# DLRM tower kernel: a four-slot ring for the hot tables with separate semaphores for ids and rows, layer work interleaved with transposes, and the last tile's tail split between the Scalar and Vector engines

A Trainium2 kernel in raw Bass, reviewed for correctness before it was run.

## The reference

~~~python
import numpy as np
import jax
import jax.numpy as jnp
def _softmax(x, axis=-1):
    return jax.nn.softmax(x, axis=axis)
def _gelu(x):
    return jax.nn.gelu(x, approximate=True)
def _silu(x):
    return jax.nn.silu(x)
def _sigmoid(x):
    return jax.nn.sigmoid(x)
def _layernorm(x, axis=-1, eps=1e-05):
    m = jnp.mean(x, axis=axis, keepdims=True)
    v = jnp.var(x, axis=axis, keepdims=True)
    return (x - m) / jnp.sqrt(v + eps)
def _scatter_add(tgt, idx, src, axis=0):
    return tgt.at[idx].add(src)
def _segment_sum(src, seg, n):
    return jax.ops.segment_sum(src, seg, n)
kernel_name = 'mk_dlrm_tower_d1_rec_r8_4ba464'
def setup_inputs(seed: int=0):
    np.random.seed(seed)
    _w = jnp.asarray
    def _rec_inputs():
        import jax
        import jax.numpy as jnp
        _tk = jax.random.key(seed)
        ids = jnp.stack([jax.random.randint(jax.random.fold_in(_tk, 200 + f), (512,), 0, v, jnp.int32) for f, v in enumerate([125000, 1000, 1250, 1250, 1250, 1000, 1250, 1000, 1250, 1000, 12500, 12500, 1000, 12500, 1250, 1250, 12500, 12500, 1000, 1250, 12500, 1250, 12500, 12500, 1000, 1000])], axis=1)
        tbl_0 = 0.05 * jax.random.normal(jax.random.fold_in(_tk, 500 + 0), (125000, 128), jnp.float32)
        tbl_1 = 0.05 * jax.random.normal(jax.random.fold_in(_tk, 500 + 1), (1000, 128), jnp.float32)
        tbl_2 = 0.05 * jax.random.normal(jax.random.fold_in(_tk, 500 + 2), (1250, 128), jnp.float32)
        tbl_3 = 0.05 * jax.random.normal(jax.random.fold_in(_tk, 500 + 3), (1250, 128), jnp.float32)
        tbl_4 = 0.05 * jax.random.normal(jax.random.fold_in(_tk, 500 + 4), (1250, 128), jnp.float32)
        tbl_5 = 0.05 * jax.random.normal(jax.random.fold_in(_tk, 500 + 5), (1000, 128), jnp.float32)
        tbl_6 = 0.05 * jax.random.normal(jax.random.fold_in(_tk, 500 + 6), (1250, 128), jnp.float32)
        tbl_7 = 0.05 * jax.random.normal(jax.random.fold_in(_tk, 500 + 7), (1000, 128), jnp.float32)
        tbl_8 = 0.05 * jax.random.normal(jax.random.fold_in(_tk, 500 + 8), (1250, 128), jnp.float32)
        tbl_9 = 0.05 * jax.random.normal(jax.random.fold_in(_tk, 500 + 9), (1000, 128), jnp.float32)
        tbl_10 = 0.05 * jax.random.normal(jax.random.fold_in(_tk, 500 + 10), (12500, 128), jnp.float32)
        tbl_11 = 0.05 * jax.random.normal(jax.random.fold_in(_tk, 500 + 11), (12500, 128), jnp.float32)
        tbl_12 = 0.05 * jax.random.normal(jax.random.fold_in(_tk, 500 + 12), (1000, 128), jnp.float32)
        tbl_13 = 0.05 * jax.random.normal(jax.random.fold_in(_tk, 500 + 13), (12500, 128), jnp.float32)
        tbl_14 = 0.05 * jax.random.normal(jax.random.fold_in(_tk, 500 + 14), (1250, 128), jnp.float32)
        tbl_15 = 0.05 * jax.random.normal(jax.random.fold_in(_tk, 500 + 15), (1250, 128), jnp.float32)
        tbl_16 = 0.05 * jax.random.normal(jax.random.fold_in(_tk, 500 + 16), (12500, 128), jnp.float32)
        tbl_17 = 0.05 * jax.random.normal(jax.random.fold_in(_tk, 500 + 17), (12500, 128), jnp.float32)
        tbl_18 = 0.05 * jax.random.normal(jax.random.fold_in(_tk, 500 + 18), (1000, 128), jnp.float32)
        tbl_19 = 0.05 * jax.random.normal(jax.random.fold_in(_tk, 500 + 19), (1250, 128), jnp.float32)
        tbl_20 = 0.05 * jax.random.normal(jax.random.fold_in(_tk, 500 + 20), (12500, 128), jnp.float32)
        tbl_21 = 0.05 * jax.random.normal(jax.random.fold_in(_tk, 500 + 21), (1250, 128), jnp.float32)
        tbl_22 = 0.05 * jax.random.normal(jax.random.fold_in(_tk, 500 + 22), (12500, 128), jnp.float32)
        tbl_23 = 0.05 * jax.random.normal(jax.random.fold_in(_tk, 500 + 23), (12500, 128), jnp.float32)
        tbl_24 = 0.05 * jax.random.normal(jax.random.fold_in(_tk, 500 + 24), (1000, 128), jnp.float32)
        tbl_25 = 0.05 * jax.random.normal(jax.random.fold_in(_tk, 500 + 25), (1000, 128), jnp.float32)
        _rk = jax.random.fold_in(_tk, 7)
        r_dense_x = -0.000514642 + 1.00011 * jax.random.normal(jax.random.fold_in(_rk, 101), (512, 128), jnp.float32)
        W_top1 = 0.0456912 * jax.random.normal(jax.random.fold_in(_tk, 801), (479, 512), jnp.float32)
        W_top2 = 0.0441942 * jax.random.normal(jax.random.fold_in(_tk, 802), (512, 256), jnp.float32)
        W_top3 = 0.0625 * jax.random.normal(jax.random.fold_in(_tk, 803), (256, 1), jnp.float32)
        b_top1 = jnp.zeros((512,), jnp.float32)
        b_top2 = jnp.zeros((256,), jnp.float32)
        return (r_dense_x, ids, tbl_0, tbl_1, tbl_2, tbl_3, tbl_4, tbl_5, tbl_6, tbl_7, tbl_8, tbl_9, tbl_10, tbl_11, tbl_12, tbl_13, tbl_14, tbl_15, tbl_16, tbl_17, tbl_18, tbl_19, tbl_20, tbl_21, tbl_22, tbl_23, tbl_24, tbl_25, W_top1, b_top1, W_top2, b_top2, W_top3)
    r_dense_x, ids, tbl_0, tbl_1, tbl_2, tbl_3, tbl_4, tbl_5, tbl_6, tbl_7, tbl_8, tbl_9, tbl_10, tbl_11, tbl_12, tbl_13, tbl_14, tbl_15, tbl_16, tbl_17, tbl_18, tbl_19, tbl_20, tbl_21, tbl_22, tbl_23, tbl_24, tbl_25, W_top1, b_top1, W_top2, b_top2, W_top3 = _rec_inputs()
    def _L0_rec_setup():
        import jax, jax.numpy as jnp
        import numpy as np
        F = 26
        D = 128
        B = 2048
        _TRIU_I, _TRIU_J = np.triu_indices(F + 1, k=1)
        _TRIU_I = jnp.asarray(_TRIU_I)
        _TRIU_J = jnp.asarray(_TRIU_J)
        key = jax.random.key(seed)
        k1, k2 = jax.random.split(key)
        sparse_x = jax.random.normal(k1, (B, F, D), dtype=jnp.float32)
        dense_x = jax.random.normal(k2, (B, D), dtype=jnp.float32)
        return {'sparse_x': sparse_x, 'dense_x': dense_x}
    _L0_rec_all = _L0_rec_setup()
    _L0_rec_in = {k: v for k, v in _L0_rec_all.items() if k in ()}
    del _L0_rec_all
    return {'r_dense_x': r_dense_x, 'ids': ids, 'tbl_0': tbl_0, 'tbl_1': tbl_1, 'tbl_2': tbl_2, 'tbl_3': tbl_3, 'tbl_4': tbl_4, 'tbl_5': tbl_5, 'tbl_6': tbl_6, 'tbl_7': tbl_7, 'tbl_8': tbl_8, 'tbl_9': tbl_9, 'tbl_10': tbl_10, 'tbl_11': tbl_11, 'tbl_12': tbl_12, 'tbl_13': tbl_13, 'tbl_14': tbl_14, 'tbl_15': tbl_15, 'tbl_16': tbl_16, 'tbl_17': tbl_17, 'tbl_18': tbl_18, 'tbl_19': tbl_19, 'tbl_20': tbl_20, 'tbl_21': tbl_21, 'tbl_22': tbl_22, 'tbl_23': tbl_23, 'tbl_24': tbl_24, 'tbl_25': tbl_25, 'W_top1': W_top1, 'b_top1': b_top1, 'W_top2': W_top2, 'b_top2': b_top2, 'W_top3': W_top3}
def reference(r_dense_x, ids, tbl_0, tbl_1, tbl_2, tbl_3, tbl_4, tbl_5, tbl_6, tbl_7, tbl_8, tbl_9, tbl_10, tbl_11, tbl_12, tbl_13, tbl_14, tbl_15, tbl_16, tbl_17, tbl_18, tbl_19, tbl_20, tbl_21, tbl_22, tbl_23, tbl_24, tbl_25, W_top1, b_top1, W_top2, b_top2, W_top3):
    import jax
    import jax.numpy as jnp
    def _L0_rec_ref(sparse_x, dense_x):
        import jax, jax.numpy as jnp
        import numpy as np
        F = 26
        D = 128
        B = 2048
        _TRIU_I, _TRIU_J = np.triu_indices(F + 1, k=1)
        _TRIU_I = jnp.asarray(_TRIU_I)
        _TRIU_J = jnp.asarray(_TRIU_J)
        combined = jnp.concatenate([sparse_x, dense_x[:, None, :]], axis=1)
        interact = jnp.einsum('bfd,bgd->bfg', combined, combined)
        return interact[:, _TRIU_I, _TRIU_J]
    e = jnp.stack([tbl_0[ids[:, 0]], tbl_1[ids[:, 1]], tbl_2[ids[:, 2]], tbl_3[ids[:, 3]], tbl_4[ids[:, 4]], tbl_5[ids[:, 5]], tbl_6[ids[:, 6]], tbl_7[ids[:, 7]], tbl_8[ids[:, 8]], tbl_9[ids[:, 9]], tbl_10[ids[:, 10]], tbl_11[ids[:, 11]], tbl_12[ids[:, 12]], tbl_13[ids[:, 13]], tbl_14[ids[:, 14]], tbl_15[ids[:, 15]], tbl_16[ids[:, 16]], tbl_17[ids[:, 17]], tbl_18[ids[:, 18]], tbl_19[ids[:, 19]], tbl_20[ids[:, 20]], tbl_21[ids[:, 21]], tbl_22[ids[:, 22]], tbl_23[ids[:, 23]], tbl_24[ids[:, 24]], tbl_25[ids[:, 25]]], axis=1)
    z = _L0_rec_ref(e, r_dense_x)
    z = z.reshape(z.shape[0], -1)
    h = jnp.concatenate([z, r_dense_x], axis=1)
    h = jnp.maximum(h @ W_top1 + b_top1, 0.0)
    h = jnp.maximum(h @ W_top2 + b_top2, 0.0)
    y = h @ W_top3
    return y
_drawn_inputs = setup_inputs
def setup_inputs(seed=0):
    import zlib
    import numpy as np
    out = dict(_drawn_inputs(seed))
    spreads = {'b_top1': (0.0, 0.1), 'b_top2': (0.0, 0.1)}
    factors = {}
    for name, (base, spread) in spreads.items():
        noise = np.random.default_rng([zlib.crc32(name.encode()), seed]).standard_normal(out[name].shape)
        drawn = base * np.exp(spread * noise) if base else spread * noise
        out[name] = jnp.asarray(drawn.astype(out[name].dtype))
    for name, factor in factors.items():
        out[name] = (out[name] * factor).astype(out[name].dtype)
    return out
~~~

## The kernel before

This version passed the check below.

~~~python
from contextlib import ExitStack
import concourse.bass as bass
from concourse import mybir
F32 = mybir.dt.float32
F16 = mybir.dt.float16
BF16 = mybir.dt.bfloat16
U32 = mybir.dt.uint32
I32 = mybir.dt.int32
ALU = mybir.AluOpType
ACT = mybir.ActivationFunctionType
P = 128
BATCH = 512
D = 128
TILES = BATCH // P
NTAB = 26
NVEC = NTAB + 1
SLOTS = 32
PART_COLS = 7
QUAD = 4
NCOL = NVEC - 1
HALF = 64
H1, H2 = 512, 256
HC1, HC2 = H1 // P, H2 // P
BANK = 512
HOT = [1, 5, 7, 9, 12, 18, 24]
HOT_PARTS = 125
COLD = [f for f in range(NTAB) if f not in HOT]
GROUP = 4
SLOT_FIELD = [NTAB] + COLD + HOT
TURNED = 1 + len(COLD)
GROUPS = [list(range(a, min(a + GROUP, TURNED))) for a in range(0, TURNED, GROUP)]
NG = len(GROUPS)
PART_RANGE = [(1 + PART_COLS * s, min(NVEC, 1 + PART_COLS * (s + 1))) for s in range(4)]
def build(nc, x, ids, ids_t, tables, w1_pairs, w1_dense, b1, w2, b2, w3, out):
    hot_rows = [tables[f].shape[0] // HOT_PARTS for f in HOT]
    max_chunks = max(hot_rows)
    n_hot = len(HOT)
    with ExitStack() as ctx:
        def sb(name, shape, dt):
            return ctx.enter_context(nc.sbuf_tensor(name, shape, dt))
        def psum(name, shape, dt=F32):
            return ctx.enter_context(nc.psum_tensor(name, shape, dt))
        def sem(name):
            return ctx.enter_context(nc.semaphore(name))
        idx = sb("idx", [P, TILES, NTAB], U32)
        rows = sb("rows", [P, TILES, TURNED, D], F32)
        ident = sb("ident", [P, P], F32)
        XT = sb("XT", [P, BATCH, SLOTS], F32)
        denseT = sb("denseT", [P, BATCH], F32)
        PAIRS = sb("PAIRS", [P, PART_COLS, BATCH], F32)
        W1P = sb("W1P", [P, PART_COLS, H1], F32)
        W1D = sb("W1D", [P, H1], F32)
        W2 = sb("W2", [P, HC1, H2], F32)
        W3 = sb("W3", [P, HC2], F32)
        B1 = sb("B1", [P, HC1], F32)
        B2 = sb("B2", [P, HC2], F32)
        h1 = sb("h1", [P, 2, HC1, P], F32)
        h2 = sb("h2", [P, 2, HC2, P], F32)
        y = sb("y", [1, BATCH], F32)
        hot_tab = [sb(f"hot_tab{i}", [P, max_chunks * D], F32) for i in range(2)]
        hot_rest = [sb(f"hot_rest{i}", [P, max_chunks * D], F32) for i in range(2)]
        hot_low = [sb(f"hot_low{i}", [P, max_chunks * D], BF16) for i in range(2)]
        hot_ids = [sb(f"hot_ids{i}", [P, BATCH], I32) for i in range(2)]
        hot_idsf = sb("hot_idsf", [P, BATCH], F16)
        onehot = [sb(f"onehot{i}", [P, max_chunks, BATCH], BF16) for i in range(2)]
        row_no_i = {n: sb(f"row_no_i{n}", [P, n], I32) for n in sorted(set(hot_rows))}
        row_no = {n: sb(f"row_no{n}", [P, n], F32) for n in sorted(set(hot_rows))}
        turn_ps = [psum(f"turn_ps{i}", [P, BANK]) for i in range(2)]
        gram_ps = psum("gram_ps", [P, 4, BANK])
        h1_ps = psum("h1_ps", [P, HC1, P])
        h2_ps = psum("h2_ps", [P, BANK])
        idx_in = sem("idx_in")
        dense_in = sem("dense_in")
        w1_in = sem("w1_in")
        w2_in = sem("w2_in")
        bias_in = sem("bias_in")
        hot_in = [sem(f"hot_in{i}") for i in range(2)]
        gathered = [sem(f"gathered{g}") for g in range(NG)]
        ident_zero = sem("ident_zero")
        ident_ready = sem("ident_ready")
        iota_ready = sem("iota_ready")
        row_no_ready = sem("row_no_ready")
        cleared = sem("cleared")
        rest_ready = sem("rest_ready")
        low_ready = sem("low_ready")
        idsf_ready = sem("idsf_ready")
        onehot_ready = sem("onehot_ready")
        turned = sem("turned")
        turn_read = {"act": sem("turn_read_act"), "dve": sem("turn_read_dve")}
        gram_ready = sem("gram_ready")
        pairs_act = sem("pairs_act")
        pairs_dve = sem("pairs_dve")
        h1_sum = sem("h1_sum")
        h1_ready = sem("h1_ready")
        h2_sum = sem("h2_sum")
        h2_ready = sem("h2_ready")
        y_sum = sem("y_sum")
        y_ready = sem("y_ready")
        stored = sem("stored")
        block = ctx.enter_context(nc.Block())
        early = [("turn", 0, g) for g in range(NG)] + [("turn", 1, g) for g in range(NG)]
        fills = []
        for n in range(n_hot):
            fills.append(("hot", n))
            if n >= 1 and n - 1 < len(early):
                fills.append(early[n - 1])
        done_early = max(0, n_hot - 1)
        before_gram = [[] for _ in range(TILES)]
        before_gram[0] = early[done_early:NG]
        next_tile = [[] for _ in range(TILES)]
        next_tile[0] = early[max(done_early, NG):]
        for t in range(1, TILES - 1):
            next_tile[t] = [("turn", t + 1, g) for g in range(NG)]
        fills += before_gram[0]
        for t in range(TILES):
            fills += next_tile[t]
        fill_no = {item: i for i, item in enumerate(fills)}
        n_first = len(fills) - sum(len(later) for later in next_tile)
        reader = ["act"] * n_first + ["dve"] * (len(fills) - n_first)
        def wait_emptied(eng, upto):
            for who in ("act", "dve"):
                count = reader[:upto + 1].count(who)
                if count:
                    eng.wait_ge(turn_read[who], count)
        def fills_for_tile(t):
            return max(fill_no[i] for i in [("hot", n) for n in range(n_hot)] + [("turn", t, g) for g in range(NG)])
        def gather_count(g):
            return sum(1 for s in GROUPS[g] if s > 0)
        @block.sync
        def _(sp):
            sp.dma_start(idx[:], ids.bitcast(U32).rearrange("(t p) f -> p t f", p=P)).then_inc(idx_in, 16)
            def load_hot(n):
                if n >= 2:
                    sp.wait_ge(turned, fill_no[("hot", n - 2)] + 1)
                f, c = HOT[n], hot_rows[n]
                sp.dma_start(hot_tab[n % 2][0:HOT_PARTS, 0:c * D],
                             tables[f].rearrange("(p c) d -> p (c d)", c=c)).then_inc(hot_in[n % 2], 16)
                sp.dma_start(hot_ids[n % 2][:], ids_t[f:f + 1, :].broadcast_to([P, BATCH])).then_inc(hot_in[n % 2], 16)
            load_hot(0)
            load_hot(1)
            sp.dma_start(rows[:, :, 0, :], x.rearrange("(t p) d -> p t d", p=P)).then_inc(dense_in, 16)
            load_hot(2)
            sp.dma_start(W1P[:], w1_pairs).then_inc(w1_in, 16)
            sp.dma_start(W1D[:], w1_dense).then_inc(w1_in, 16)
            sp.dma_start(W2[:], w2.rearrange("(c p) n -> p c n", p=P)).then_inc(w2_in, 16)
            with nc.allow_non_contiguous_dma(reason="a few hundred words of biases and W_top3"):
                sp.dma_start(W3[:], w3.rearrange("(c p) n -> p (c n)", p=P)).then_inc(w2_in, 16)
                sp.dma_start(B1[:], b1.rearrange("(c p) -> p c", p=P)).then_inc(bias_in, 16)
                sp.dma_start(B2[:], b2.rearrange("(c p) -> p c", p=P)).then_inc(bias_in, 16)
            for n in range(3, n_hot):
                load_hot(n)
            sp.wait_ge(y_ready, TILES)
            sp.dma_start(out.rearrange("b o -> o b"), y[:]).then_inc(stored, 16)
            sp.wait_ge(stored, 16)
        @block.gpsimd
        def _(pool):
            pool.wait_ge(ident_zero, 1)
            pool.affine_select(out=ident[:], in_=ident[:], compare_op=ALU.not_equal, fill=1.0, base=0,
                               pattern=[[-1, P]], channel_multiplier=1).then_inc(ident_ready, 1)
            for n in sorted(row_no_i):
                pool.iota(row_no_i[n][:], pattern=[[1, n]], base=0, channel_multiplier=n).then_inc(iota_ready, 1)
            pool.wait_ge(idx_in, 16)
            for t in range(TILES):
                for g in range(NG):
                    if t:
                        pool.wait_ge(gathered[g], 16 * gather_count(g) * t)
                    for s in GROUPS[g]:
                        if s:
                            f = SLOT_FIELD[s]
                            pool.indirect_dma_start(
                                rows[:, t, s, :], None, tables[f],
                                bass.IndirectOffsetOnAxis(ap=idx[:, t, f:f + 1], axis=0)).then_inc(gathered[g], 16)
        def empty_bank(eng, copy, i):
            eng.wait_ge(turned, i + 1)
            ps = turn_ps[i % 2]
            item = fills[i]
            if item[0] == "hot":
                copy(XT[:, :, TURNED + item[1]], ps[:]).then_inc(turn_read[reader[i]], 1)
                return
            _, t, g = item
            s0, n = GROUPS[g][0], len(GROUPS[g])
            here = slice(t * P, (t + 1) * P)
            if s0 == 0:
                copy(denseT[:, here], ps[:, 0:P])
            copy(XT[:, here, s0:s0 + n].rearrange("d s f -> d f s"),
                 ps[:, 0:n * P].rearrange("d (f s) -> d f s", f=n)).then_inc(turn_read[reader[i]], 1)
        def move_pairs(eng, copy, t, half, quads, done):
            eng.wait_ge(gram_ready, 2 * t + half + 1)
            for j in quads:
                for s in range(4):
                    lo, hi = PART_RANGE[s]
                    src = gram_ps[32 * j:32 * j + 32, :, 0:QUAD * QUAD * NCOL] \
                        .rearrange("a k (q n) -> a k q n", q=QUAD)[:, :, :, j * NCOL + lo - 1:j * NCOL + hi - 1]
                    b0 = t * P + half * HALF
                    dst = PAIRS[32 * s:32 * s + 32, 0:hi - lo, b0:b0 + HALF] \
                        .rearrange("a n (k q j) -> a k q j n", q=QUAD, j=QUAD)[:, :, :, j, :]
                    last = copy(dst, src)
            last.then_inc(done, 1)
        @block.scalar
        def _(act):
            def copy(dst, src):
                return nc.scalar.copy(dst, src)
            def relu1(t, n):
                act.wait_ge(h1_sum, t + 1)
                nc.scalar.activation(h1[:, t % 2, n, :], h1_ps[:, n, :], ACT.Relu,
                                     bias=B1[:, n:n + 1]).then_inc(h1_ready, 1)
            def relu2(t):
                for n in range(HC2):
                    act.wait_ge(h2_sum, t + 1)
                    nc.scalar.activation(h2[:, t % 2, n, :], h2_ps[:, n * P:(n + 1) * P], ACT.Relu,
                                         bias=B2[:, n:n + 1]).then_inc(h2_ready, 1)
                act.wait_ge(y_sum, t + 1)
                copy(y[0:1, t * P:(t + 1) * P], h2_ps[0:1, H2:H2 + P]).then_inc(y_ready, 1)
            for i in range(n_first):
                empty_bank(act, copy, i)
            act.wait_ge(bias_in, 32)
            for t in range(TILES):
                move_pairs(act, copy, t, 0, (0, 1), pairs_act)
                if t:
                    for n in range(HC1):
                        relu1(t - 1, n)
                move_pairs(act, copy, t, 1, (0, 1), pairs_act)
                if t:
                    relu2(t - 1)
            for n in range(HC1):
                relu1(TILES - 1, n)
            relu2(TILES - 1)
        @block.vector
        def _(dve):
            def copy(dst, src):
                return nc.vector.tensor_copy(dst, src)
            nc.vector.memset(ident[:], 0.0).then_inc(ident_zero, 1)
            nc.vector.memset(XT[:, :, NVEC:SLOTS], 0.0).then_inc(cleared, 1)
            lo, hi = PART_RANGE[3]
            nc.vector.memset(PAIRS[96:128, hi - lo:PART_COLS, :], 0.0).then_inc(cleared, 1)
            for k, n in enumerate(sorted(row_no_i)):
                dve.wait_ge(iota_ready, k + 1)
                copy(row_no[n][:], row_no_i[n][:]).then_inc(row_no_ready, 1)
            dve.wait_ge(row_no_ready, len(row_no))
            for n in range(n_hot):
                b, c = n % 2, hot_rows[n]
                part = slice(0, HOT_PARTS)
                dve.wait_ge(hot_in[b], 32 * (n // 2 + 1))
                if n >= 2:
                    dve.wait_ge(turned, fill_no[("hot", n - 2)] + 1)
                if n >= 1:
                    dve.wait_ge(onehot_ready, sum(hot_rows[:n]))
                copy(hot_idsf[:], hot_ids[b][:]).then_inc(idsf_ready, 1)
                high = hot_tab[b][part, 0:c * D].bitcast(BF16)[:, 1::2]
                nc.vector.tensor_tensor(hot_rest[b][part, 0:c * D], hot_tab[b][part, 0:c * D], high,
                                        ALU.subtract).then_inc(rest_ready, 1)
                dve.wait_ge(idsf_ready, n + 1)
                for k in range(c):
                    nc.vector.tensor_scalar(onehot[b][part, k, :], hot_idsf[part, :], row_no[c][part, k:k + 1], None,
                                            ALU.is_equal).then_inc(onehot_ready, 1)
                dve.wait_ge(rest_ready, n + 1)
                mid = hot_rest[b][part, 0:c * D].bitcast(BF16)[:, 1::2]
                nc.vector.tensor_tensor(hot_low[b][part, 0:c * D], hot_rest[b][part, 0:c * D], mid,
                                        ALU.subtract).then_inc(low_ready, 1)
            for t in range(TILES):
                move_pairs(dve, copy, t, 0, (2, 3), pairs_dve)
                if t == 0:
                    for item in next_tile[0]:
                        empty_bank(dve, copy, fill_no[item])
                move_pairs(dve, copy, t, 1, (2, 3), pairs_dve)
                if t:
                    for item in next_tile[t]:
                        empty_bank(dve, copy, fill_no[item])
        @block.tensor
        def _(pe):
            pe.wait_ge(ident_ready, 1)
            def bank_free(i):
                if i >= 2:
                    wait_emptied(pe, i - 2)
            def fill(item):
                i = fill_no[item]
                ps = turn_ps[i % 2]
                bank_free(i)
                if item[0] == "hot":
                    n = item[1]
                    b, c = n % 2, hot_rows[n]
                    part = slice(0, HOT_PARTS)
                    words = [hot_tab[b][part, 0:c * D].bitcast(BF16), hot_rest[b][part, 0:c * D].bitcast(BF16)]
                    pe.wait_ge(rest_ready, n + 1)
                    for which in range(3):
                        if which == 2:
                            pe.wait_ge(low_ready, n + 1)
                        for k in range(c):
                            if which == 0:
                                pe.wait_ge(onehot_ready, sum(hot_rows[:n]) + k + 1)
                            if which < 2:
                                w = words[which][:, 2 * k * D + 1:2 * (k + 1) * D:2]
                            else:
                                w = hot_low[b][part, k * D:(k + 1) * D]
                            last = nc.tensor.matmul(ps[:], w, onehot[b][part, k, :],
                                                    start=(which == 0 and k == 0), stop=(which == 2 and k == c - 1))
                    last.then_inc(turned, 1)
                    return
                _, t, g = item
                if gather_count(g):
                    pe.wait_ge(gathered[g], 16 * gather_count(g) * (t + 1))
                if GROUPS[g][0] == 0:
                    pe.wait_ge(dense_in, 16)
                for k, s in enumerate(GROUPS[g]):
                    last = nc.tensor.transpose(ps[:, k * P:(k + 1) * P], rows[:, t, s, :], ident[:])
                last.then_inc(turned, 1)
            def gram(t, half):
                wait_emptied(pe, fills_for_tile(t))
                b = 2 * t + half
                if b:
                    pe.wait_ge(pairs_act, b)
                    pe.wait_ge(pairs_dve, b)
                for q in range(HALF // QUAD):
                    s0 = t * P + half * HALF + q * QUAD
                    four = XT[:, s0:s0 + QUAD, :]
                    o = (q % QUAD) * QUAD * NCOL
                    last = nc.tensor.matmul(gram_ps[:, q // QUAD, o:o + QUAD * NCOL],
                                            four.rearrange("d s f -> d (s f)"), four[:, :, 1:NVEC],
                                            start=True, stop=True)
                last.then_inc(gram_ready, 1)
            def layer1(t, s0, ns, final):
                here = slice(t * P + s0, t * P + s0 + ns)
                if t and s0 == 0:
                    pe.wait_ge(h1_ready, HC1 * t)
                for n in range(HC1):
                    hid = slice(n * P, (n + 1) * P)
                    o = h1_ps[:, n, s0:s0 + ns]
                    nc.tensor.matmul(o, W1D[:, hid], denseT[:, here], start=True, stop=False)
                    for k in range(PART_COLS):
                        last = nc.tensor.matmul(o, W1P[:, k, hid], PAIRS[:, k, here], start=False,
                                                stop=(k == PART_COLS - 1))
                if final:
                    last.then_inc(h1_sum, 1)
            def layer23(t):
                if t:
                    pe.wait_ge(y_ready, t)
                for n in range(HC2):
                    for k in range(HC1):
                        if n == 0:
                            pe.wait_ge(h1_ready, HC1 * t + k + 1)
                        last = nc.tensor.matmul(h2_ps[:, n * P:(n + 1) * P], W2[:, k, n * P:(n + 1) * P],
                                                h1[:, t % 2, k, :], start=(k == 0), stop=(k == HC1 - 1))
                last.then_inc(h2_sum, 1)
                pe.wait_ge(h2_ready, HC2 * (t + 1))
                for k in range(HC2):
                    last = nc.tensor.matmul(h2_ps[0:1, H2:H2 + P], W3[:, k:k + 1], h2[:, t % 2, k, :],
                                            start=(k == 0), stop=(k == HC2 - 1))
                last.then_inc(y_sum, 1)
            for item in fills[:n_first]:
                fill(item)
            pe.wait_ge(cleared, 2)
            pe.wait_ge(w1_in, 32)
            pe.wait_ge(w2_in, 32)
            for t in range(TILES):
                gram(t, 0)
                if t:
                    pe.wait_ge(pairs_act, 2 * t)
                    layer1(t - 1, 0, P, True)
                else:
                    for item in next_tile[0]:
                        fill(item)
                gram(t, 1)
                if t:
                    for item in next_tile[t]:
                        fill(item)
                    layer23(t - 1)
            t = TILES - 1
            pe.wait_ge(pairs_act, 2 * t + 1)
            pe.wait_ge(pairs_dve, 2 * t + 1)
            layer1(t, 0, HALF, False)
            pe.wait_ge(pairs_act, 2 * t + 2)
            pe.wait_ge(pairs_dve, 2 * t + 2)
            layer1(t, HALF, HALF, True)
            layer23(t)
def pair_rows():
    rows = []
    slot = {f: s for s, f in enumerate(SLOT_FIELD)}
    n = 0
    for i in range(NVEC):
        for j in range(i + 1, NVEC):
            a, g = sorted((slot[i], slot[j]))
            s, k = divmod(g - 1, PART_COLS)
            rows.append((32 * s + a, k, n))
            n += 1
    return rows, n
def kernel(**inputs):
    import numpy as _np
    import concourse.bacc as _bacc
    from concourse import mybir as _mybir
    from concourse.bass_utils import run_bass_kernel_spmd as _run
    nc = _bacc.Bacc("TRN2", target_bir_lowering=False, num_devices=1)
    arrays, args = {}, {}
    def give(name, a):
        a = _np.ascontiguousarray(a)
        arrays[f"in_{name}_dram"] = a
        args[name] = nc.dram_tensor(f"in_{name}_dram", a.shape, _mybir.dt.from_np(a.dtype), kind="ExternalInput").ap()
        return args[name]
    x = give("r_dense_x", inputs["r_dense_x"])
    ids = give("ids", inputs["ids"])
    ids_t = give("ids_t", _np.asarray(inputs["ids"]).T)
    tables = [give(f"tbl_{f}", inputs[f"tbl_{f}"]) for f in range(NTAB)]
    w1 = _np.asarray(inputs["W_top1"])
    where, n_pairs = pair_rows()
    p, k, r = (_np.array(c) for c in zip(*where))
    w1_pairs = _np.zeros((P, PART_COLS, H1), w1.dtype)
    w1_pairs[p, k] = w1[r]
    w1p = give("w1_pairs", w1_pairs)
    w1d = give("w1_dense", w1[n_pairs:])
    b1 = give("b_top1", inputs["b_top1"])
    w2 = give("W_top2", inputs["W_top2"])
    b2 = give("b_top2", inputs["b_top2"])
    w3 = give("W_top3", inputs["W_top3"])
    out = nc.dram_tensor("out_0_dram", (BATCH, 1), _mybir.dt.float32, kind="ExternalOutput").ap()
    build(nc, x, ids, ids_t, tables, w1p, w1d, b1, w2, b2, w3, out)
    r = _run(nc, [arrays], core_ids=[0])
    return r.results[0]["out_0_dram"]
~~~

## The change

The change prefetches hot tables deeper, with four slots of table rows and ids, and lets the one-hot build start as soon as the ids arrive. On the tensor engine, layer 1 of the previous tile is interleaved with the next tile's transposes, and layer 3 moves one step later so that the engine does not wait on the ReLU. For the last tile, the hidden outputs spread over PSUM banks that have become idle, so the Scalar and Vector engines can each apply part of the bias and ReLU while later matmuls run.

~~~diff
--- before.py
+++ after.py
@@ -21,8 +21,10 @@
 HALF = 64
 H1, H2 = 512, 256
 HC1, HC2 = H1 // P, H2 // P
 BANK = 512
+AMONG = 3
+RING = 4
 HOT = [1, 5, 7, 9, 12, 18, 24]
 HOT_PARTS = 125
 COLD = [f for f in range(NTAB) if f not in HOT]
 GROUP = 4
@@ -56,12 +58,12 @@
         B2 = sb("B2", [P, HC2], F32)
         h1 = sb("h1", [P, 2, HC1, P], F32)
         h2 = sb("h2", [P, 2, HC2, P], F32)
         y = sb("y", [1, BATCH], F32)
-        hot_tab = [sb(f"hot_tab{i}", [P, max_chunks * D], F32) for i in range(2)]
+        hot_tab = [sb(f"hot_tab{i}", [P, max_chunks * D], F32) for i in range(RING)]
         hot_rest = [sb(f"hot_rest{i}", [P, max_chunks * D], F32) for i in range(2)]
         hot_low = [sb(f"hot_low{i}", [P, max_chunks * D], BF16) for i in range(2)]
-        hot_ids = [sb(f"hot_ids{i}", [P, BATCH], I32) for i in range(2)]
+        hot_ids = [sb(f"hot_ids{i}", [P, BATCH], I32) for i in range(RING)]
         hot_idsf = sb("hot_idsf", [P, BATCH], F16)
         onehot = [sb(f"onehot{i}", [P, max_chunks, BATCH], BF16) for i in range(2)]
         row_no_i = {n: sb(f"row_no_i{n}", [P, n], I32) for n in sorted(set(hot_rows))}
         row_no = {n: sb(f"row_no{n}", [P, n], F32) for n in sorted(set(hot_rows))}
@@ -73,9 +75,10 @@
         dense_in = sem("dense_in")
         w1_in = sem("w1_in")
         w2_in = sem("w2_in")
         bias_in = sem("bias_in")
-        hot_in = [sem(f"hot_in{i}") for i in range(2)]
+        hot_in = [sem(f"hot_in{i}") for i in range(RING)]
+        ids_in = [sem(f"ids_in{i}") for i in range(RING)]
         gathered = [sem(f"gathered{g}") for g in range(NG)]
         ident_zero = sem("ident_zero")
         ident_ready = sem("ident_ready")
         iota_ready = sem("iota_ready")
@@ -93,8 +96,10 @@
         h1_sum = sem("h1_sum")
         h1_ready = sem("h1_ready")
         h2_sum = sem("h2_sum")
         h2_ready = sem("h2_ready")
+        h1_ready_dve = sem("h1_ready_dve")
+        h2_ready_dve = sem("h2_ready_dve")
         y_sum = sem("y_sum")
         y_ready = sem("y_ready")
         stored = sem("stored")
         block = ctx.enter_context(nc.Block())
@@ -129,26 +134,29 @@
         @block.sync
         def _(sp):
             sp.dma_start(idx[:], ids.bitcast(U32).rearrange("(t p) f -> p t f", p=P)).then_inc(idx_in, 16)
             def load_hot(n):
-                if n >= 2:
-                    sp.wait_ge(turned, fill_no[("hot", n - 2)] + 1)
-                f, c = HOT[n], hot_rows[n]
-                sp.dma_start(hot_tab[n % 2][0:HOT_PARTS, 0:c * D],
-                             tables[f].rearrange("(p c) d -> p (c d)", c=c)).then_inc(hot_in[n % 2], 16)
-                sp.dma_start(hot_ids[n % 2][:], ids_t[f:f + 1, :].broadcast_to([P, BATCH])).then_inc(hot_in[n % 2], 16)
+                if n >= RING:
+                    sp.wait_ge(turned, fill_no[("hot", n - RING)] + 1)
+                f = HOT[n]
+                sp.dma_start(hot_ids[n % RING][:], ids_t[f:f + 1, :].broadcast_to([P, BATCH])) \
+                    .then_inc(ids_in[n % RING], 16)
+                sp.dma_start(hot_tab[n % RING][0:HOT_PARTS, 0:hot_rows[n] * D],
+                             tables[f].rearrange("(p c) d -> p (c d)", c=hot_rows[n])) \
+                    .then_inc(hot_in[n % RING], 16)
             load_hot(0)
             load_hot(1)
             sp.dma_start(rows[:, :, 0, :], x.rearrange("(t p) d -> p t d", p=P)).then_inc(dense_in, 16)
             load_hot(2)
+            load_hot(3)
             sp.dma_start(W1P[:], w1_pairs).then_inc(w1_in, 16)
             sp.dma_start(W1D[:], w1_dense).then_inc(w1_in, 16)
             sp.dma_start(W2[:], w2.rearrange("(c p) n -> p c n", p=P)).then_inc(w2_in, 16)
             with nc.allow_non_contiguous_dma(reason="a few hundred words of biases and W_top3"):
                 sp.dma_start(W3[:], w3.rearrange("(c p) n -> p (c n)", p=P)).then_inc(w2_in, 16)
                 sp.dma_start(B1[:], b1.rearrange("(c p) -> p c", p=P)).then_inc(bias_in, 16)
                 sp.dma_start(B2[:], b2.rearrange("(c p) -> p c", p=P)).then_inc(bias_in, 16)
-            for n in range(3, n_hot):
+            for n in range(RING, n_hot):
                 load_hot(n)
             sp.wait_ge(y_ready, TILES)
             sp.dma_start(out.rearrange("b o -> o b"), y[:]).then_inc(stored, 16)
             sp.wait_ge(stored, 16)
@@ -183,8 +191,16 @@
             if s0 == 0:
                 copy(denseT[:, here], ps[:, 0:P])
             copy(XT[:, here, s0:s0 + n].rearrange("d s f -> d f s"),
                  ps[:, 0:n * P].rearrange("d (f s) -> d f s", f=n)).then_inc(turn_read[reader[i]], 1)
+        def h1_out(t, n):
+            if t == TILES - 1 and n >= 2:
+                return turn_ps[n - 2][:, 0:P]
+            return h1_ps[:, n, :]
+        def h2_out(t, n):
+            if t == TILES - 1 and n == 1:
+                return gram_ps[:, 0, 0:P]
+            return h2_ps[:, n * P:(n + 1) * P]
         def move_pairs(eng, copy, t, half, quads, done):
             eng.wait_ge(gram_ready, 2 * t + half + 1)
             for j in quads:
                 for s in range(4):
@@ -200,73 +216,94 @@
         def _(act):
             def copy(dst, src):
                 return nc.scalar.copy(dst, src)
             def relu1(t, n):
-                act.wait_ge(h1_sum, t + 1)
-                nc.scalar.activation(h1[:, t % 2, n, :], h1_ps[:, n, :], ACT.Relu,
+                nc.scalar.activation(h1[:, t % 2, n, :], h1_out(t, n), ACT.Relu,
                                      bias=B1[:, n:n + 1]).then_inc(h1_ready, 1)
-            def relu2(t):
-                for n in range(HC2):
-                    act.wait_ge(h2_sum, t + 1)
-                    nc.scalar.activation(h2[:, t % 2, n, :], h2_ps[:, n * P:(n + 1) * P], ACT.Relu,
-                                         bias=B2[:, n:n + 1]).then_inc(h2_ready, 1)
+            def relu2(t, n):
+                nc.scalar.activation(h2[:, t % 2, n, :], h2_out(t, n), ACT.Relu,
+                                     bias=B2[:, n:n + 1]).then_inc(h2_ready, 1)
+            def keep_y(t):
                 act.wait_ge(y_sum, t + 1)
                 copy(y[0:1, t * P:(t + 1) * P], h2_ps[0:1, H2:H2 + P]).then_inc(y_ready, 1)
             for i in range(n_first):
                 empty_bank(act, copy, i)
             act.wait_ge(bias_in, 32)
             for t in range(TILES):
                 move_pairs(act, copy, t, 0, (0, 1), pairs_act)
+                if t >= 2:
+                    keep_y(t - 2)
                 if t:
+                    act.wait_ge(h1_sum, t)
                     for n in range(HC1):
                         relu1(t - 1, n)
                 move_pairs(act, copy, t, 1, (0, 1), pairs_act)
                 if t:
-                    relu2(t - 1)
-            for n in range(HC1):
-                relu1(TILES - 1, n)
-            relu2(TILES - 1)
+                    act.wait_ge(h2_sum, t)
+                    for n in range(HC2):
+                        relu2(t - 1, n)
+            t = TILES - 1
+            keep_y(t - 1)
+            act.wait_ge(h1_sum, t + 1)
+            relu1(t, 0)
+            relu1(t, 1)
+            act.wait_ge(h1_sum, t + 3)
+            relu1(t, 3)
+            act.wait_ge(h2_sum, t + 1)
+            relu2(t, 0)
+            keep_y(t)
         @block.vector
         def _(dve):
             def copy(dst, src):
                 return nc.vector.tensor_copy(dst, src)
+            def relu_dve(t, n):
+                dve.wait_ge(h1_sum, t + 2)
+                nc.vector.tensor_scalar(h1[:, t % 2, n, :], h1_out(t, n), B1[:, n:n + 1], 0.0,
+                                        ALU.add, ALU.max).then_inc(h1_ready_dve, 1)
+            def relu_last(t):
+                dve.wait_ge(h2_sum, t + 2)
+                nc.vector.tensor_scalar(h2[:, t % 2, 1, :], h2_out(t, 1), B2[:, 1:2], 0.0,
+                                        ALU.add, ALU.max).then_inc(h2_ready_dve, 1)
             nc.vector.memset(ident[:], 0.0).then_inc(ident_zero, 1)
-            nc.vector.memset(XT[:, :, NVEC:SLOTS], 0.0).then_inc(cleared, 1)
-            lo, hi = PART_RANGE[3]
-            nc.vector.memset(PAIRS[96:128, hi - lo:PART_COLS, :], 0.0).then_inc(cleared, 1)
             for k, n in enumerate(sorted(row_no_i)):
                 dve.wait_ge(iota_ready, k + 1)
                 copy(row_no[n][:], row_no_i[n][:]).then_inc(row_no_ready, 1)
             dve.wait_ge(row_no_ready, len(row_no))
+            part = slice(0, HOT_PARTS)
             for n in range(n_hot):
                 b, c = n % 2, hot_rows[n]
-                part = slice(0, HOT_PARTS)
-                dve.wait_ge(hot_in[b], 32 * (n // 2 + 1))
+                tab = hot_tab[n % RING][part, 0:c * D]
+                dve.wait_ge(ids_in[n % RING], 16 * (n // RING + 1))
                 if n >= 2:
                     dve.wait_ge(turned, fill_no[("hot", n - 2)] + 1)
                 if n >= 1:
                     dve.wait_ge(onehot_ready, sum(hot_rows[:n]))
-                copy(hot_idsf[:], hot_ids[b][:]).then_inc(idsf_ready, 1)
-                high = hot_tab[b][part, 0:c * D].bitcast(BF16)[:, 1::2]
-                nc.vector.tensor_tensor(hot_rest[b][part, 0:c * D], hot_tab[b][part, 0:c * D], high,
-                                        ALU.subtract).then_inc(rest_ready, 1)
+                copy(hot_idsf[:], hot_ids[n % RING][:]).then_inc(idsf_ready, 1)
                 dve.wait_ge(idsf_ready, n + 1)
                 for k in range(c):
                     nc.vector.tensor_scalar(onehot[b][part, k, :], hot_idsf[part, :], row_no[c][part, k:k + 1], None,
                                             ALU.is_equal).then_inc(onehot_ready, 1)
+                dve.wait_ge(hot_in[n % RING], 16 * (n // RING + 1))
+                high = tab.bitcast(BF16)[:, 1::2]
+                nc.vector.tensor_tensor(hot_rest[b][part, 0:c * D], tab, high, ALU.subtract).then_inc(rest_ready, 1)
                 dve.wait_ge(rest_ready, n + 1)
                 mid = hot_rest[b][part, 0:c * D].bitcast(BF16)[:, 1::2]
                 nc.vector.tensor_tensor(hot_low[b][part, 0:c * D], hot_rest[b][part, 0:c * D], mid,
                                         ALU.subtract).then_inc(low_ready, 1)
+                if n == 0:
+                    nc.vector.memset(XT[:, :, NVEC:SLOTS], 0.0).then_inc(cleared, 1)
+                    lo, hi = PART_RANGE[3]
+                    nc.vector.memset(PAIRS[96:128, hi - lo:PART_COLS, :], 0.0).then_inc(cleared, 1)
             for t in range(TILES):
                 move_pairs(dve, copy, t, 0, (2, 3), pairs_dve)
-                if t == 0:
-                    for item in next_tile[0]:
-                        empty_bank(dve, copy, fill_no[item])
+                for item in next_tile[t][:AMONG]:
+                    empty_bank(dve, copy, fill_no[item])
                 move_pairs(dve, copy, t, 1, (2, 3), pairs_dve)
-                if t:
-                    for item in next_tile[t]:
-                        empty_bank(dve, copy, fill_no[item])
+                for item in next_tile[t][AMONG:]:
+                    empty_bank(dve, copy, fill_no[item])
+            t = TILES - 1
+            relu_dve(t, 2)
+            relu_last(t)
         @block.tensor
         def _(pe):
             pe.wait_ge(ident_ready, 1)
             def bank_free(i):
@@ -279,11 +316,13 @@
                 if item[0] == "hot":
                     n = item[1]
                     b, c = n % 2, hot_rows[n]
                     part = slice(0, HOT_PARTS)
-                    words = [hot_tab[b][part, 0:c * D].bitcast(BF16), hot_rest[b][part, 0:c * D].bitcast(BF16)]
-                    pe.wait_ge(rest_ready, n + 1)
+                    words = [hot_tab[n % RING][part, 0:c * D].bitcast(BF16), hot_rest[b][part, 0:c * D].bitcast(BF16)]
+                    pe.wait_ge(hot_in[n % RING], 16 * (n // RING + 1))
                     for which in range(3):
+                        if which == 1:
+                            pe.wait_ge(rest_ready, n + 1)
                         if which == 2:
                             pe.wait_ge(low_ready, n + 1)
                         for k in range(c):
                             if which == 0:
@@ -317,33 +356,45 @@
                     last = nc.tensor.matmul(gram_ps[:, q // QUAD, o:o + QUAD * NCOL],
                                             four.rearrange("d s f -> d (s f)"), four[:, :, 1:NVEC],
                                             start=True, stop=True)
                 last.then_inc(gram_ready, 1)
-            def layer1(t, s0, ns, final):
-                here = slice(t * P + s0, t * P + s0 + ns)
-                if t and s0 == 0:
+            def layer1_part(t, n):
+                if t and n == 0:
                     pe.wait_ge(h1_ready, HC1 * t)
-                for n in range(HC1):
-                    hid = slice(n * P, (n + 1) * P)
-                    o = h1_ps[:, n, s0:s0 + ns]
-                    nc.tensor.matmul(o, W1D[:, hid], denseT[:, here], start=True, stop=False)
-                    for k in range(PART_COLS):
-                        last = nc.tensor.matmul(o, W1P[:, k, hid], PAIRS[:, k, here], start=False,
-                                                stop=(k == PART_COLS - 1))
-                if final:
+                here = slice(t * P, (t + 1) * P)
+                hid = slice(n * P, (n + 1) * P)
+                nc.tensor.matmul(h1_out(t, n), W1D[:, hid], denseT[:, here], start=True, stop=False)
+                for k in range(PART_COLS):
+                    last = nc.tensor.matmul(h1_out(t, n), W1P[:, k, hid], PAIRS[:, k, here], start=False,
+                                            stop=(k == PART_COLS - 1))
+                final = t == TILES - 1
+                if (n in (1, 2, 3)) if final else (n == HC1 - 1):
                     last.then_inc(h1_sum, 1)
-            def layer23(t):
+            def layer2(t):
+                final = t == TILES - 1
                 if t:
                     pe.wait_ge(y_ready, t)
                 for n in range(HC2):
                     for k in range(HC1):
-                        if n == 0:
-                            pe.wait_ge(h1_ready, HC1 * t + k + 1)
-                        last = nc.tensor.matmul(h2_ps[:, n * P:(n + 1) * P], W2[:, k, n * P:(n + 1) * P],
+                        if n == 0 and not final and k == 0:
+                            pe.wait_ge(h1_ready, HC1 * (t + 1))
+                        if n == 0 and final and k == 0:
+                            pe.wait_ge(h1_ready, HC1 * t + 2)
+                        if n == 0 and final and k == 2:
+                            pe.wait_ge(h1_ready_dve, 1)
+                        if n == 0 and final and k == 3:
+                            pe.wait_ge(h1_ready, HC1 * t + 3)
+                        last = nc.tensor.matmul(h2_out(t, n), W2[:, k, n * P:(n + 1) * P],
                                                 h1[:, t % 2, k, :], start=(k == 0), stop=(k == HC1 - 1))
-                last.then_inc(h2_sum, 1)
-                pe.wait_ge(h2_ready, HC2 * (t + 1))
+                    if final or n == HC2 - 1:
+                        last.then_inc(h2_sum, 1)
+            def layer3(t):
+                final = t == TILES - 1
                 for k in range(HC2):
+                    if final and k == 1:
+                        pe.wait_ge(h2_ready_dve, 1)
+                    elif k == 0:
+                        pe.wait_ge(h2_ready, HC2 * t + (1 if final else HC2))
                     last = nc.tensor.matmul(h2_ps[0:1, H2:H2 + P], W3[:, k:k + 1], h2[:, t % 2, k, :],
                                             start=(k == 0), stop=(k == HC2 - 1))
                 last.then_inc(y_sum, 1)
             for item in fills[:n_first]:
@@ -352,27 +403,29 @@
             pe.wait_ge(w1_in, 32)
             pe.wait_ge(w2_in, 32)
             for t in range(TILES):
                 gram(t, 0)
-                if t:
-                    pe.wait_ge(pairs_act, 2 * t)
-                    layer1(t - 1, 0, P, True)
-                else:
-                    for item in next_tile[0]:
-                        fill(item)
+                if t >= 2:
+                    layer3(t - 2)
+                among = next_tile[t][:AMONG]
+                for n in range(HC1):
+                    if t:
+                        layer1_part(t - 1, n)
+                    if n < len(among):
+                        fill(among[n])
                 gram(t, 1)
                 if t:
-                    for item in next_tile[t]:
-                        fill(item)
-                    layer23(t - 1)
+                    layer2(t - 1)
+                for item in next_tile[t][AMONG:]:
+                    fill(item)
             t = TILES - 1
-            pe.wait_ge(pairs_act, 2 * t + 1)
-            pe.wait_ge(pairs_dve, 2 * t + 1)
-            layer1(t, 0, HALF, False)
+            layer3(t - 1)
             pe.wait_ge(pairs_act, 2 * t + 2)
             pe.wait_ge(pairs_dve, 2 * t + 2)
-            layer1(t, HALF, HALF, True)
-            layer23(t)
+            for n in range(HC1):
+                layer1_part(t, n)
+            layer2(t)
+            layer3(t)
 def pair_rows():
     rows = []
     slot = {f: s for s, f in enumerate(SLOT_FIELD)}
     n = 0
~~~

## The check

The check is the build for the chip, then a run in the instruction-level simulator with its race detector on. The run must end, and the outputs must be finite and agree with the reference within bounds. The ways it can end:

A. it passes
B. a data race: two accesses to the same memory (SBUF, PSUM or DRAM) that nothing orders, a PSUM bank conflict among them
C. a semaphore race: a wait that different increments can meet, or an increment or clear that is not ordered with a wait and can change what the wait sees
D. deadlock or hang: instructions wait on each other for ever, whether the build finds the cycle, the simulator stops, or the run times out
E. NaN or inf turns up in an output or on the way
F. wrong values: finite, but they differ from the reference by more than the check allows
G. a read of memory that was never written or still holds another tile's data, or an access out of bounds
H. the build refuses the kernel: no space, an operand or instruction that the hardware rules do not allow, or a check of the builder such as low-precision accumulation
I. the chip stops the program with an error

## The review, before the run

**Trip values.** All seven hot tables have 1000 rows, so c = 8. `fills` has 27 items: hot0..hot6 are numbers 0, 1, 3, 5, 7, 9, 11. T0g0..g4 are 2, 4, 6, 8, 10, and T1g0 is 12. `n_first` is 13, and the Vector engine empties 13..26.

**Space.** The ring adds 2×4096 + 2×2048 bytes per partition. The new sum is about 206,850 bytes. The Trainium skill's SBUF page gives about 208 KiB (212,992) usable, so it fits with roughly 6 KB left. PSUM stays at exactly 8 banks.

**Hot ring.** Loads 4, 5 and 6 wait for `turned` ≥ 1, 2 and 4, the completed fills of hot0, hot1 and hot2.
- Such a fill has waited on `onehot_ready`, `rest_ready` and `low_ready`. Every reader of the old `hot_ids` and `hot_tab` slot is therefore finished.
- `ids_in` and `hot_in` each get one DMA per trip. The next increment is issued only after both waiters have passed, so 16·(n//4+1) is unambiguous.
- The tensor engine now reads `hot_tab` before `rest_ready`, but it waits on `hot_in` itself.
- `hot_rest`, `hot_low` and `onehot` keep two slots, guarded by `turned` of hot n−2.

**Moved memsets.** The clear of `XT[:, :, NVEC:SLOTS]` can now overlap the Scalar engine's write of slot 20. The elements are disjoint. `move_pairs` already had two engines writing interleaved elements of `PAIRS`. The tensor engine still waits `cleared` ≥ 2 before the first gram.

**Interleaved fills.** Trip 1 runs gram(1,0), then fills 17, 18 and 19 between the layer-1 parts.
- Fill 19 needs 5 Vector reads (13..17). The Vector engine empties 17 right after `move_pairs(1,0)`, which needs only `gram_ready` 3. Its `[:AMONG]` split matches the tensor engine's, so there is no cycle.
- Each layer-1 part is a complete start/stop group before a fill begins in another bank.

**Layers, tiles 0–2.**
- `h1_sum` is 1, 2, 3. `layer1_part(t,0)` waits `h1_ready` ≥ 4t, so `h1_ps` has been read out.
- `layer3(t)` waits `h2_ready` ≥ 2t+2.
- `layer2(t)` waits `y_ready` ≥ t. `keep_y(t-2)` precedes the Scalar engine's wait for `h1_sum`, so that wait is always met.

**Last tile, the place that deserves the least trust.**
- `h1_sum` becomes 4 after n=1, 5 after n=2 and 6 after n=3. The waits are Scalar 4, Vector 5 (`t + 2`) and Scalar 6 (`t + 3`).
- n=2 and n=3 go to `turn_ps[0]` and `turn_ps[1]`. gram(3,·) waited for all 13 Scalar and 14 Vector reads, so both banks are free.
- `h1_ready` reaches 14 after n=0 and n=1, and 15 after n=3. Layer 2 waits 14, then `h1_ready_dve` 1, then 15, matching k = 0, 2, 3.
- Layer 2's second output uses `gram_ps[:, 0, 0:P]`, after both pair counts reach 8.
- `h2_sum` is 4 then 5. Scalar waits 4 and reads `h2_ps`; Vector waits 5 and reads gram bank 0. The tensor engine is in another bank each time.
- Layer 3 waits `h2_ready` 7, then `h2_ready_dve` 1. `y_ready` ends at 4, as the store needs.

**Biases on the Vector engine.** It reads `B1` and `B2` with no `bias_in` wait of its own. The order is transitive: `act.wait_ge(bias_in, 32)` precedes every `pairs_act` increment. The tensor engine waits on those before `h1_sum`, and the Vector engine waits on `h1_sum`.

**Reused h1 and h2 slots.** The Vector writes to `h1[:, 1, 2]` and `h2[:, 1, 1]` follow tile 1's readers through the tensor engine's in-order `h1_sum` and `h2_sum`.

**Numerics and initialisation.** `tensor_scalar` with add then max against 0.0 equals bias plus ReLU. The whole 128-column ranges read from the borrowed banks are freshly written with `start=True` on the first matmul.

Chances: A 88%, B 4%, C 2%, D 2%, E 0.5%, F 1%, G 0.5%, H 1.5%, I 0.5%.
Forecast: A

## The result

The version passed the check.

## Which parts matter

Each of these was run through the same check:

- the change without its part at lines 283 to 374 (from `words = [hot_tab[b][part, 0:c * D].bitcast(BF16), hot_rest[b][part, 0:`) of the kernel before: failed with a data race ("RaceCondition: Single-core race (core 0) / READ(hot_tab0) without proper synchronization with prior op WRITE(hot_tab0) that updates hot_in0 to 32, but this READ only waited on hot_in0 >= 16. The prior op is SDMA packets on HWDGE queue of SP (qSPDynamicHW) engines 0,1,2,3,4 (#17 on engine 0). / Prior Instruction I-70 :  SP DMACopy out=[dt.float32@hot_tab0_set:[[1024, 125], [1, 1024]]] in=[dt.float32@in_tbl_12_dram_set:[[1024, 125], [1, 1024]]] queue=qSPDynamicHW mode=Copy oob_is_err=True cce_op=AluOpType.bypass single_packet=False ant_dge_precooked=True  ")

## Why

The only other run reverts the range 283 to 374 of the kernel before, which counts out as all the changed tensor-engine code, from the `words = [hot_tab[b]...` line to the final `layer23(t)`. Everything else stays new.

**The ring.** Loads now go to `hot_tab[n % RING]`, and a load with n ≥ 4 waits for `fill_no[("hot", n - RING)] + 1`. Load 4 (`tbl_12`) therefore overwrites slot 0 once the fill of hot 0 is done. The passing version has the tensor engine read `hot_tab[n % RING]` after `pe.wait_ge(hot_in[n % RING], 16 * (n // RING + 1))`, so load 4 conflicts with no later reader of the old contents.

The reverted tensor code reads `hot_tab[b]` with b = n % 2. Hot 2 then reads slot 0, while the Vector engine prepares hot 2 from slot 2. Load 4 waits only for the fill of hot 0, so nothing orders it against that read. The message fits: a read of `hot_tab0` that waited for `hot_in0 >= 16`, against the write of `in_tbl_12_dram` that raises it to 32. It does not name the reader. Hot 2's fill follows by elimination: hot 0's read precedes the write through `turned`, and the fills of hot 4 and hot 6 follow Vector waits for 32. Had the schedule been kind, the same code would still have multiplied the wrong table's high words.

**Semaphores split in two.** `ids_in` and `hot_in` each have one DMA per slot and trip. The next load waits for a fill that comes after the passed waits, so 16 and 32 each mean one load. The tensor engine now starts before `rest_ready`, so its own `hot_in` wait orders the first pass against the DMA. `rest_ready` and `low_ready` guard the second and third passes. Keeping the old 32-per-trip wait would ask for increments that no longer come in time (not run).

**Layer 1 among the fills.** The dropped `pairs_act` wait before layer 1 is covered by `gram(t, 0)`, which waits for both pair semaphores at b = 2t. Both engines cut `next_tile[t]` at `AMONG`, so the tensor engine's wait for a free bank meets Vector reads placed early enough. Unequal cuts could stop both (not run).

**The last tile.** `h1_sum` goes from 3 to 4, 5 and 6 as parts 1, 2 and 3 end. The waits are `t + 1`, `t + 2` and `t + 3`, with t = 3. Parts 2 and 3 go to the two `turn_ps` banks, which are free because the grams of tile 3 waited for all 27 reads. Layer 2's second half goes to bank 0 of `gram_ps`, after both pair counts reach 8. While an engine reads a finished bank, the tensor engine writes a different one. `h1_ready` ends at 15 and `h2_ready` at 7, and the waits ask for no more, since `h1_ready_dve` and `h2_ready_dve` count the Vector shares. Leaving both halves of layer 2 in `h2_ps` would let the Scalar engine read a bank still being written (not run).

**Biases.** The Vector engine has no `bias_in` wait. It is ordered through `act.wait_ge(bias_in, 32)`, then `pairs_act`, the tensor engine and `h1_sum`.

**Not settled.** The reverted range holds the ring index, the added wait and the tensor engine's layer reordering together. The run separates none of them and reports one race, at the ring, so it says nothing about the last tile's code. Those places rest on the counts above and on the full version's pass.

## On a chip

The Trainium skill's PSUM page says that two engines on one bank and quadrant at the same time raise an error and spoil data. The code orders the last tile's borrowed banks by semaphore, but no run on a chip is shown. Nothing shown settles whether the new overlap makes the kernel faster.

## The review in hindsight

The forecast of A was right. Its ring step covers the buffers where the reverted tensor code raced: "Loads 4, 5 and 6 wait for `turned` ≥ 1, 2 and 4" and "it waits on `hot_in` itself" are both right, and they order the reads because the tensor engine now reads `hot_tab[n % RING]`.

The review gave the last tile the least trust, and its counts there (4, 5, 6 for `h1_sum`, 15 for `h1_ready`, 7 for `h2_ready`) agree with the code. The run with a part left out failed at the ring instead, but it reports only that one race, so it does not rank the two places. The review did not say that `n % RING` must agree in the load, the Vector engine and the tensor engine, though the slots it traced imply it.

## What to carry to other kernels

When a buffer ring gets deeper, check that the loader and every reader use the same modulus, and that the loader's reuse wait goes back by the same depth. In the run with the tensor code reverted, the reader left on the old modulus read a slot with nothing ordering it against a later load, and the race detector named that load. When a reader is moved ahead of the wait that used to cover it, find the wait that now orders it after the DMA, its own on the DMA's semaphore or one through another engine, and count its trips.
